# A change to a kernel

A Trainium2 kernel in raw Bass. Each change is traced through the code before it is run; then its result is given, and at the end why.

## The inputs

From the reference program:

~~~python
kernel_name = 'mk_perceiver_d1_seqx_r8_8704a6'
~~~

The reference program's inputs, by name, type and shape:

~~~text
x: float32 [1, 64, 256]
ctx_2048: float32 [1, 6272, 256]
L0_xattn_Wq: float32 [256, 256]
L0_xattn_Wk: float32 [256, 256]
L0_xattn_Wv: float32 [256, 256]
L0_attn_wq_codes: float32 [256, 2048]
L0_attn_wq_scales: float32 [8, 2048]
L0_attn_bq: float32 [2048]
L0_attn_wk_codes: float32 [256, 2048]
L0_attn_wk_scales: float32 [8, 2048]
L0_attn_bk: float32 [2048]
L0_attn_wv_codes: float32 [256, 2048]
L0_attn_wv_scales: float32 [8, 2048]
L0_attn_bv: float32 [2048]
L0_attn_wo_codes: float32 [2048, 256]
L0_attn_wo_scales: float32 [64, 256]
L0_attn_bo: float32 [256]
L0_ffn_gate_w: float32 [8, 256]
L0_ffn_gate_bias: float32 [8]
L0_ffn_shared_gw: float32 [704, 256]
L0_ffn_shared_dw: float32 [256, 352]
L0_ffn_up_w: float32 [8, 352, 256]
L0_ffn_down_w: float32 [8, 256, 176]
~~~

## The kernel

This version passes the check below. Parts that the changes do not touch are left out, as marked.

~~~python
from contextlib import ExitStack
import concourse.bass as bass
from concourse import mybir
F32 = mybir.dt.float32
F32R = mybir.dt.float32r
F16 = mybir.dt.float16
U32 = mybir.dt.uint32
ACT = mybir.ActivationFunctionType
ALU = mybir.AluOpType
AX_X = mybir.AxisListType.X
P = 128
N = 64
D = 256
DC = D // P
M = 6272
T = M // P
XH, XD = 32, 8
PAIRS = XH // 2
TERMS = 3
ROWS = TERMS * XD
RT = P // 4
KC = XH * RT // P
RG = P // RT
VW = 2 * XD + 1
CT = 32
CG = P // CT
HALF = N * XH // 2
SH, SD = 16, 128
HJ = SH // 2
HB = HJ // 2
FEAT = SH * SD
QB = 32
WS = 1024
RING = 4
NSL = DC * FEAT // WS
NB = D // QB
NQKV = 3 * NSL
UNITS = 4 * NSL
EARLY, LATE = 3, 14
# ... lines 40 to 54 stand in the diff
    def __init__(self, i, c):
        self.i, self.c = i, c
    def ahead(self, k):
        return Tile(self.i, self.c + k)
    def exists(self):
        return self.i is not None or 0 <= self.c < T
    def slot(self, n):
        return self.c % n
    def count(self, per=1, plus=0):
        at = per * self.c + plus
# ... lines 65 to 78 stand in the diff
    for c in range(LOOP1, LAST + 1):
        body(Tile(None, c))
def wait(engine, semaphore, count):
    if count is not None:
        engine.wait_ge(semaphore, count)
def perceiver(nc, x, ctx_t, xwq, xwkv, codes, scales, wo_scales, qkv_bias, bo, gate_w, gate_bias,
              up_w, down_w, eye, expert_ids, out):
    with ExitStack() as stack:
        def sb(name, shape, dt=F32):
            return stack.enter_context(nc.sbuf_tensor(name, shape, dt))
# ... lines 89 to 91 left out
        def ready(name):
            if name not in once:
                once[name] = sem(name)
            return once[name]
# ... lines 96 to 99 left out
        eps_rms = sb("eps_rms", [P, 1])
        x_sb = sb("x_sb", [N, D])
        wq_sb = sb("wq_sb", [P, DC, D])
        wkv_f = sb("wkv_f", [P, DC, 2 * D])
        wkv_hi = sb("wkv_hi", [P, DC, 2 * D], F32R)
        wkv_lo = sb("wkv_lo", [P, DC, 2 * D], F32R)
        w_all = sb("w_all", [P, 4 * NSL, WS])
        s_ring = sb("s_ring", [P, RING, WS // DC])
        bias_t = sb("bias_t", [SD, 3, SH])
        bo_sb = sb("bo_sb", [N, D])
# ... lines 110 to 132 stand in the diff
        mv = sb("mv", [N, 2])
        rs = sb("rs", [N, 4])
        q_f = sb("q_f", [N, D])
        q_sq = sb("q_sq", [N, D])
        q_ss = sb("q_ss", [N, 3, XH])
        q_n = sb("q_n", [N, D])
        q_room = sb("q_room", [N, XH, RT], F16)
        o_sb = sb("o_sb", [P, CG * P])
        o_den = sb("o_den", [N, 2, PAIRS])
        o_cat = sb("o_cat", [N, PAIRS, 2, XD])
        x1 = sb("x1", [N, D])
        x1b, x2 = q_f, q_sq
        qk_sb = room[:, 0:FEAT].rearrange("p (w s n) -> p w s n", w=2, s=2)
        v_tok = room[:, FEAT:FEAT + 1024]
        pT = room[:, 3072:3584].rearrange("p (i m) -> p i m", m=P)
# ... lines 148 to 160 left out
        g_m1 = sb("g_m1", [P, E])
        g_m = sb("g_m", [P, E])
        g_w = sb("g_w", [P, E])
        g_sum = sb("g_sum", [P, 2])
        g_we = sb("g_we", [P, E // 2])
# ... lines 166 to 172 stand in the diff
        ps_qkT = [[ps[:, 6, :], ps[:, 0, :]], [ps[:, 7, :], ps[:, 1, :]]]
        ps_v = [ps[:, 4, :], ps[:, 5, :]]
        ps_s = [ps[:, 2 + s, 0:2 * P] for s in range(2)]
        ps_pT = [ps[:, 6 + s, 0:2 * P] for s in range(2)]
        ps_oTh = [[ps[:, 2 * s + b, 0:HB * N].rearrange("p (j n) -> p j n", n=N) for b in range(2)] for s in range(2)]
        ps_wo, ps_down = ps[:, 7, 0:D], ps[:, 6, 0:D]
        ctx_in = [sem(f"ctx_in{k}") for k in range(4)]
        ctx_hi_done, ctx_lo_done = sem("ctx_hi_done"), sem("ctx_lo_done")
        kv_mm, sq_done, ss_done = sem("kv_mm"), sem("sq_done"), sem("ss_done")
        ln_done, r_done, kn_done = sem("ln_done"), sem("r_done"), sem("kn_done")
        k1_done, k2_done, v_done = sem("k1_done"), sem("k2_done"), sem("v_done")
        keys_in = [sem(f"keys_in{k}") for k in range(4)]
        scores_mm, exp_done, pv_done = sem("scores_mm"), sem("exp_done"), sem("pv_done")
        unit_in = [sem(f"unit_in{u}") for u in range(UNITS)]
        unit_done = sem("unit_done")
        qk_mm, v_mm, q_out, k_out, v_out = sem("qk_mm"), sem("v_mm"), sem("q_out"), sem("k_out"), sem("v_out")
# ... lines 189 to 197 left out
        def key_part(tile, a):
            return key_parts(tile)[:, :, a, :]
        block = stack.enter_context(nc.Block())
        @block.sync
        def _(sp):
            sp.dma_start(x_sb[:], x).then_inc(ready("x_in"), 16)
            sp.dma_start(wkv_f[:, 1], xwkv[:, 1]).then_inc(ready("wkv_in1"), 16)
            def load(t):
                if t >= 4:
                    sp.wait_ge(ctx_hi_done, t - 3)
                    sp.wait_ge(ctx_lo_done, t - 3)
                sp.dma_start(ctx_f[:, t % 4], ctx_t[t]).then_inc(ctx_in[t % 4], 16)
            def turn(t):
                sp.wait_ge(k2_done, t + 1)
                if t >= 4:
                    sp.wait_ge(scores_mm, t - 3)
                rows = k12[:, t % 4].rearrange("p h w -> p (h w)")
                sp.dma_start_transpose(kT[:, t % 4], rows).then_inc(keys_in[t % 4], 16)
            def load_codes(u, half):
                cols = slice(half * 512, (half + 1) * 512)
                sp.dma_start(w_all[:, u, cols], codes[:, u, cols]).then_inc(unit_in[u], 16)
            def load_scales(u):
                if u < NQKV:
                    if u >= RING:
                        sp.wait_ge(unit_done, u - RING + 1)
                    sp.dma_start(s_ring[:, u % RING], scales[u].unsqueeze(0).to_broadcast(
                        [P // NB, NB, 512])).then_inc(unit_in[u], 16)
                else:
                    k = DC * (u % 2)
                    sp.wait_ge(unit_done, u - 1 if u >= LATE else NQKV - RING + k + DC)
# ... lines 228 to 241 stand in the diff
                if EARLY <= u < LATE and piece == 2:
                    load_scales(u)
# ... lines 244 to 271 stand in the diff
        @block.gpsimd
        def _(pool):
            pool.memset(zeros[:], 0.0).then_inc(ready("zeros"), 1)
            pool.memset(q_room[:, :, ROWS:RT], 0.0).then_inc(ready("pads"), 1)
            pool.memset(k12[:, :, :, ROWS:RT], 0.0).then_inc(ready("pads"), 1)
            pool.memset(v_sb[:, :, :, VW - 1], 1.0).then_inc(ready("v_ones"), 1)
            pool.wait_ge(ready("eye_in"), 16)
            nc.gpsimd.tensor_copy(ident16[:], ident[:]).then_inc(ready("ident16"), 1)
            def dequantise(u, piece):
                if piece == 0:
                    pool.wait_ge(unit_in[u], 3 * 16)
                w = w_all[:, u].rearrange("p (c n) -> p c n", c=DC)
                if u < NQKV:
                    scale = s_ring[:, u % RING].unsqueeze(1).to_broadcast([P, DC, WS // DC])
                else:
                    scale = s_ring[:, DC * (u % 2):DC * (u % 2) + DC]
                lo, hi = THIRDS[piece]
# ... lines 289 to 308 stand in the diff
            for u in range(LATE, UNITS):
                for piece in range(len(THIRDS)):
                    dequantise(u, piece)
        def layernorm_act(act, name):
            act.wait_ge(ready(name + "_stats"), 2)
            nc.scalar.activation(rs[:, 0:1], mv[:, 1:2], ACT.Ln, bias=eps_ln[0:N]).then_inc(ready(name + "_ln"), 1)
            act.wait_ge(ready(name + "_ln"), 1)
            nc.scalar.activation(rs[:, 1:2], rs[:, 0:1], ACT.Exp, scale=-0.5).then_inc(ready(name + "_r"), 1)
        @block.scalar
        def _(act):
# ... lines 319 to 321 left out
            act.dma_start(ctx_f[:, 0], ctx_t[0]).then_inc(ctx_in[0], 16)
            act.wait_ge(ready("eps_set"), 2)
            layernorm_act(act, "ln1")
            def rounded_weights(c):
                act.wait_ge(ready(f"wkv_in{c}"), 16)
                nc.scalar.activation(wkv_hi[:, c], wkv_f[:, c], ACT.Copy).then_inc(ready(f"wkv_hi{c}"), 1)
            rounded_weights(0)
            act.wait_ge(ctx_in[0], 16)
            nc.scalar.activation(ctx_hi[:, 0], ctx_f[:, 0], ACT.Copy).then_inc(ctx_hi_done, 1)
            rounded_weights(1)
            def queries_copied():
                act.wait_ge(ready("q_mm"), 1)
                nc.scalar.activation(q_f[:], ps[0:N, 0, 0:D], ACT.Copy).then_inc(ready("q_copied"), 1)
                act.wait_ge(ready("q_copied"), 1)
                nc.scalar.activation(q_sq[:], q_f[:], ACT.Square).then_inc(ready("q_sq"), 1)
            def queries_rms():
                act.wait_ge(ready("q_ss"), 1)
                nc.scalar.activation(q_ss[:, 1], q_ss[:, 0], ACT.Ln, bias=eps_rms[0:N],
# ... lines 340 to 373 stand in the diff
                nc.scalar.activation(qk_sb[:, 0, s], ps_qk[0][s], ACT.Copy).then_inc(q_out, 1)
                act.wait_ge(qk_mm, 2 * s + 2)
                nc.scalar.activation(qk_sb[:, 1, s], ps_qk[1][s], ACT.Copy).then_inc(k_out, 1)
            for s in range(2):
                pairs = slice(2 * s, 2 * s + 2)
                act.wait_ge(att_shifted, s + 1)
                nc.scalar.activation(s_p[:, pairs], s_p[:, pairs], ACT.Exp, scale=float(SD) ** -0.5).then_inc(att_exp, 1)
                act.wait_ge(v_mm, s + 1)
                nc.scalar.activation(v_tok[:, s * 512:(s + 1) * 512], ps_v[s], ACT.Copy).then_inc(v_out, 1)
                act.wait_ge(pT_mm, s + 1)
                nc.scalar.activation(pT[:, pairs], ps_pT[s].rearrange("p (i m) -> p i m", m=P),
                                     ACT.Copy).then_inc(pT_out, 1)
            layernorm_act(act, "ln3")
            act.wait_ge(ready("gate_mm"), 1)
            nc.scalar.activation(g_sc[:], ps[:, 6, 0:E], ACT.Sigmoid).then_inc(ready("gate_scores"), 1)
            def hidden_out(r):
                act.wait_ge(hT_mm, r + 1)
                nc.scalar.activation(heT[:, r], ps[0:HC, r, 0:2 * P].rearrange("p (s m) -> p s m", s=2),
                                     ACT.Copy).then_inc(hT_out, 1)
            for r in range(NR):
                act.wait_ge(up_mm, r + 1)
                nc.scalar.activation(sig[:, r], ps[:, r, 0:H], ACT.Sigmoid).then_inc(sig_done, 1)
# ... lines 396 to 399 left out
        def layernorm_dve(dve, name, src):
# ... lines 401 to 409 left out
            nc.vector.tensor_scalar(rs[:, 3:4], rs[:, 2:3], rs[:, 1:2], rs[:, 1:2], ALU.mult,
                                    ALU.mult).then_inc(newton, 1)
            dve.wait_ge(newton, 2)
            nc.vector.tensor_scalar(rs[:, 2:3], rs[:, 3:4], -0.5, 1.5, ALU.mult, ALU.add).then_inc(newton, 1)
            dve.wait_ge(newton, 3)
            nc.vector.tensor_scalar(rs[:, 3:4], rs[:, 2:3], rs[:, 1:2], None, ALU.mult).then_inc(newton, 1)
            dve.wait_ge(newton, 4)
            nc.vector.tensor_scalar(h_sb[:].rearrange("p (c r b) -> p b c r", c=DC, b=NB),
                                    src.rearrange("p (b c r) -> p b c r", b=NB, c=DC), mv[:, 0:1], rs[:, 3:4],
                                    ALU.subtract, ALU.mult).then_inc(ready(name + "_h"), 1)
        @block.vector
        def _(dve):
            nc.vector.memset(eps_ln[:], LN_EPS).then_inc(ready("eps_set"), 1)
# ... lines 423 to 435 stand in the diff
                nc.vector.tensor_reduce(q_ss[:, 0], q_sq[:].rearrange("p (h d) -> p h d", d=XD), AX_X,
                                        ALU.add).then_inc(ready("q_ss"), 1)
            def queries_split():
                dve.wait_ge(ready("q_r"), 1)
                nc.vector.scalar_tensor_tensor(
                    qn, q_f[:].rearrange("p (h d) -> p h d", d=XD), float(XD) ** -0.5,
                    q_ss[:, 2].unsqueeze(2).to_broadcast([N, XH, XD]), ALU.mult, ALU.mult).then_inc(
                    ready("q_n"), 1)
                dve.wait_ge(ready("q_n"), 1)
                for a in (0, 2):
                    nc.vector.tensor_copy(q_parts[:, :, a, :], qn).then_inc(ready("q_parts"), 1)
                dve.wait_ge(ready("q_parts"), 2)
                nc.vector.tensor_tensor(q_parts[:, :, 1, :], qn, q_parts[:, :, 0, :],
                                        ALU.subtract).then_inc(ready("q_parts"), 1)
            def queries_placed():
# ... lines 451 to 510 stand in the diff
            dve.wait_ge(ready("o_den"), 1)
            for h in range(2):
                nc.vector.tensor_tensor(
                    o_cat[:, :, h, :].rearrange("p (c f) d -> p f c d", f=2),
                    ps_oT[:, h, :, h * XD:(h + 1) * XD].rearrange("p (f c) d -> p f c d", f=2),
                    o_den[:, h].rearrange("p (f c) -> p f c", f=2).unsqueeze(3).to_broadcast([N, 2, KC, XD]),
                    ALU.mult).then_inc(ready("o_cat"), 1)
# ... lines 518 to 525 left out
            nc.vector.tensor_copy(hT[:], ps[:, 5, 0:DC * N].rearrange("p (c n) -> p c n", c=DC)).then_inc(
# ... lines 527 to 534 left out
            def shifted(s):
# ... lines 536 to 540 left out
                nc.vector.tensor_tensor(s_p[:, pairs], sc, s_max[:, pairs].unsqueeze(3).to_broadcast([P, 2, 2, N]),
                                        ALU.subtract).then_inc(att_shifted, 1)
# ... lines 543 to 614 left out
        def _(pe):
            def transpose_h(name):
                pe.wait_ge(ready(name + "_h"), 1)
                for c in range(DC):
                    last = nc.tensor.transpose(ps[:, 5, c * N:(c + 1) * N], h_sb[:, c * P:(c + 1) * P],
                                               ident[0:N, 0:N])
                last.then_inc(ready(name + "_hT_mm"), 1)
            def keep_busy(n, bank=3):
                for _ in range(n):
                    nc.tensor.matmul(ps[:, bank, :], zeros[:, 0:P], zeros[:], start=True, stop=True, skip_group_check=True)
            def contract(dst, rhs, **flags):
                for c in range(DC):
                    last = nc.tensor.matmul(dst, hT[:, c, :], rhs(c), start=(c == 0), stop=(c == DC - 1))
# ... lines 628 to 633 left out
            def queries_mm():
                pe.wait_ge(ready("wq_in"), 16)
                pe.wait_ge(ready("ln1_hT"), 1)
                contract(ps[0:N, 0, 0:D], lambda c: wq_sb[:, c, :]).then_inc(ready("q_mm"), 1)
            def queries_turned():
                pe.wait_ge(ready("q_parts"), 3)
                pe.wait_ge(ready("ident16"), 1)
                pe.wait_ge(ready("pads"), 2)
                flat = q_room[:].rearrange("p r w -> p (r w)")
                for c in range(KC):
                    last = nc.tensor.transpose(ps[:, 1, :].bitcast(F16)[:, c * N:(c + 1) * N],
                                               flat[:, c * P:(c + 1) * P], ident16[0:N, 0:N])
                last.then_inc(ready("qT_mm"), 1)
            def scores(t):
                if t.i is None and t.c == 0:
# ... lines 649 to 697 stand in the diff
                    at = g * P + h * N
                    last = nc.tensor.transpose(ps[0:N, h, g * P:(g + 1) * P], o_sb[:, at:at + N], ident[:])
            last.then_inc(ready("oT_cross"), 1)
            keep_busy(16)
# ... lines 702 to 708 stand in the diff
                                                w_all[:, 3 * (2 * b + s) + w, c * 512:(c + 1) * 512],
                                                start=(c == 0), stop=(c == DC - 1), skip_group_check=True)
                return last
            def turn_heads(w, s, copied, done):
                pe.wait_ge(copied, s + 1)
                for j in range(HB):
                    last = nc.tensor.transpose(ps_qkT[w][s][:, j * P:(j + 1) * P],
                                               qk_sb[:, w, s, j * SD:(j + 1) * SD], ident[:])
                last.then_inc(done, 1)
            def attend(s):
                pe.wait_ge(biased, 2 * s + 2)
                for j in range(s * HB, (s + 1) * HB):
                    a, i = j % 2, j // 2 % 2
                    for b in range(2):
                        at = (2 * i + b) * N
                        last = nc.tensor.matmul(ps_s[s][a * N:(a + 1) * N, at:at + N], qkT[:, 0, j, b],
                                                qkT[:, 1, j, b], start=True, stop=True, skip_group_check=True)
                last.then_inc(att_mm, 1)
            def turn_probs(s):
                pe.wait_ge(att_p, s + 1)
                for i in range(2):
                    last = nc.tensor.transpose(ps_pT[s][:, i * P:(i + 1) * P],
                                               s_p[:, 2 * s + i].rearrange("p b k -> p (b k)"), ident[:])
                last.then_inc(pT_mm, 1)
            def weigh(s):
                pe.wait_ge(v_out, s + 1)
                pe.wait_ge(pT_out, s + 1)
                for j in range(s * HB, (s + 1) * HB):
                    a, i = j % 2, j // 2
                    for b in range(2):
                        last = nc.tensor.matmul(ps_oTh[s][b][:, j % HB], v_tok[b * N:(b + 1) * N, j * SD:(j + 1) * SD],
                                                pT[b * N:(b + 1) * N, i, a * N:(a + 1) * N], start=True, stop=True,
                                                skip_group_check=True)
                last.then_inc(oT_mm, 1)
            wo = w_all[:, NQKV:].rearrange("p s (h n) -> p (s h) n", n=D)
            def join_heads(s):
                pe.wait_ge(oT_out, 2 * s + 2)
                for j in range(s * HB, (s + 1) * HB):
                    for b in range(2):
# ... lines 748 to 767 stand in the diff
            pe.wait_ge(pT_out, 2)
            pe.wait_ge(unit_done, UNITS)
            join_heads(0)
            join_heads(1).then_inc(ready("wo_mm"), 1)
            keep_busy(13)
            transpose_h("ln3")
            pe.wait_ge(ready("ln3_hT"), 1)
            for a in range(2):
                for c in range(DC):
                    last = nc.tensor.matmul(ps[a * N:(a + 1) * N, 6, 0:E], hT[:, c, :], gate_sb[:, c, :],
                                            start=(c == 0), stop=(c == DC - 1), skip_group_check=True)
            last.then_inc(ready("gate_mm"), 1)
            pe.wait_ge(ready("up_in"), NR * 16)
            def go_up(r):
                for c in range(DC):
                    for a in range(2):
                        last = nc.tensor.matmul(ps[a * N:(a + 1) * N, r, 0:2 * H], hT[:, c, :], up_sb[:, c, r, a],
                                                start=(c == 0), stop=(c == DC - 1), skip_group_check=True)
                last.then_inc(up_mm, 1)
            def turn_hidden(r):
                pe.wait_ge(hid_done, r + 1)
                for s in range(2):
                    last = nc.tensor.transpose(ps[0:HC, r, s * P:(s + 1) * P], hid[:, r, s * HC:(s + 1) * HC], ident[:])
                last.then_inc(hT_mm, 1)
            def go_down(r):
                pe.wait_ge(hT_out, r + 1)
                for s in range(2):
                    for a in range(2):
                        last = nc.tensor.matmul(ps_down[a * N:(a + 1) * N], heT[:, r, s, a * N:(a + 1) * N],
# ... lines 797 to 869 left out
~~~

## The check

Each version is built for the chip and then run in the instruction-level simulator with its race detector on. The run must end, and the outputs must be finite and agree with the reference within bounds. A version can fail by a data race, a semaphore race, a deadlock, NaN or inf, wrong values, a read of memory that it has not written, or a refusal by the build. The simulator fills memory that was never written with NaN and refuses most reads of bytes that still belong to an earlier tile.

## Change 1, to the kernel above

~~~diff
--- before.py
+++ after.py
@@ -40,15 +40,16 @@
 E, TOPK, H, HS = 8, 2, 176, 352
 HC = H // 2
 NR = E // 2 + 1
-U = 8
-PROJ, KV, TR, PV = 5, 4, 3, -1
-FIRST, LAST = -(PROJ + 1), T - PV
-HEAD = KV
-LOOP0 = 1 - PV
-ITERS = (T - PROJ - 1 - LOOP0) // U
+U = 12
+SPLIT, PROJ, KEYS = 7, 5, 4
+FIRST, LAST = -1, T
+HEAD = 4
+LOOP0 = 3
+ITERS = (T - SPLIT - LOOP0) // U
 LOOP1 = LOOP0 + ITERS * U
-LAG = 7
-DEQ_AT = [3 * u + 3 * max(0, u - NQKV + 1) for u in range(LATE)]
+BANKS, VALUES, PROBS = 3, 12, 3
+LOADED = 10
+DEQ_AT = [2 + 3 * u + (1, 2)[u - NQKV] if u >= NQKV else 2 + 3 * u for u in range(LATE)]
 THIRDS = ((0, 172), (172, 344), (344, 512))
 LN_EPS, RMS_EPS = 1e-5, 1e-6
 class Tile:
@@ -65,14 +66,21 @@
         if self.i is None:
             return at if at > 0 else None
         return self.i * (U * per) + at
+    def is_odd(self):
+        return self.c % 2 == 1
+    def batch(self, plus=0):
+        if self.i is None and self.c < 2:
+            return self.c + 1 + plus if self.c + 1 + plus > 0 else None
+        at = self.c // 2 + 2 + plus
+        if self.i is None:
+            return at if at > 0 else None
+        return self.i * (U // 2) + at
     def landed(self):
         n = (self.c // 4 + 1) * 16
         return n if self.i is None else self.i * (16 * U // 4) + n
-def steps(engine, body, after):
+def steps(engine, body):
     for c in range(FIRST, LOOP0):
         body(Tile(None, c))
-        if c in after:
-            after[c]()
     with engine.Fori(0, ITERS) as i:
         for j in range(U):
             body(Tile(i, LOOP0 + j))
@@ -110,23 +118,23 @@
         gate_sb = sb("gate_sb", [P, DC, E])
         gb_sb = sb("gb_sb", [P, E])
         up_sb = sb("up_sb", [P, DC, NR, 2, 2 * H])
-        dn_sb = sb("dn_sb", [HC, NR, 2, 2, D])
         ctx_f = sb("ctx_f", [P, 4, DC, P])
         ctx_hi = sb("ctx_hi", [P, 2, DC, P], F32R)
         ctx_lo = sb("ctx_lo", [P, 2, DC, P], F32R)
         k_sq = sb("k_sq", [P, 2, D])
-        k_ss = sb("k_ss", [P, 2, XH])
-        k_ln = sb("k_ln", [P, 2, XH])
-        k_r = sb("k_r", [P, 2, XH])
+        k_ss = sb("k_ss", [P, 2, 2, XH])
+        k_ln = sb("k_ln", [P, 2, 2, XH])
+        k_r = sb("k_r", [P, 2, 2, XH])
         k_n = sb("k_n", [P, 2, D])
         k12 = sb("k12", [P, 4, XH, RT], F16)
-        v_flat = sb("v_flat", [P, 8 * PAIRS * VW])
-        v_sb = v_flat[:].rearrange("p (s r v) -> p s r v", s=8, r=PAIRS)
+        late = sb("late", [P, NR * 4 * D])
+        dn_sb = late[0:HC, :].rearrange("p (r a s d) -> p r a s d", r=NR, a=2, s=2)
+        v_sb = late[:, 0:VALUES * PAIRS * VW].rearrange("p (s r v) -> p s r v", s=VALUES, r=PAIRS)
         kT = sb("kT", [P, 4, KC, P], F16)
         qT = sb("qT", [P, KC, N], F16)
         zeros = sb("zeros", [P, 512], F16)
-        room = sb("room", [P, 4 * HALF])
-        probs = room[:, 0:4 * HALF].rearrange("p (s g n) -> p s g n", s=2, g=RG)
+        room = sb("room", [P, PROBS * 2 * HALF])
+        probs = room[:].rearrange("p (s g n) -> p s g n", s=PROBS, g=RG)
         h_sb = sb("h_sb", [N, D])
         hT = sb("hT", [P, DC, N])
         bn = sb("bn", [N, 6])
@@ -166,7 +174,7 @@
         sig, act_g, hid = (room[:, k * NR * H:(k + 1) * NR * H].rearrange("p (r n) -> p r n", n=H) for k in range(3))
         heT = room[0:HC, 3 * NR * H:3 * NR * H + 2 * NR * P].rearrange("p (r s m) -> p r s m", r=NR, s=2)
         ps = stack.enter_context(nc.psum_tensor("ps", [P, 8, 512], F32))
-        ps_kv = [ps[:, 4, :], ps[:, 5, :]]
+        ps_kv = [ps[:, 4, :], ps[:, 5, :], ps[:, 7, :]]
         ps_o = ps[:, 6, :]
         ps_oT = ps[0:N, 0:2, :].rearrange("p s (r v) -> p s r v", v=CT)
         ps_qk = [[ps[:, 0, :], ps[:, 2, :]], [ps[:, 1, :], ps[:, 3, :]]]
@@ -228,14 +236,12 @@
                     sp.dma_start(s_ring[:, k:k + DC].rearrange("p c n -> p (c n)"),
                                  wo_scales[u - NQKV].unsqueeze(0).to_broadcast(
                                      [QB, P // QB, WS])).then_inc(unit_in[u], 16)
-            def load_early(t):
-                u = t - (LAG - EARLY)
-                if u >= 0:
-                    for half in range(2):
-                        load_codes(u, half)
-                    load_scales(u)
-            def load_piece(t):
-                u, piece = divmod(t - LAG, 4)
+            def load_unit(u):
+                for half in range(2):
+                    load_codes(u, half)
+                load_scales(u)
+            def load_piece(p):
+                u, piece = divmod(p, 4)
                 u += EARLY
                 if EARLY <= u < LATE and piece < 2:
                     load_codes(u, piece)
@@ -244,28 +250,41 @@
                 if u < EARLY + len(small) and piece == 3:
                     dst, src = small[u - EARLY]
                     sp.dma_start(dst, src).then_inc(ready("small_in"), 16)
-            def load_round(r):
+            def load_up(r):
                 sp.dma_start(up_sb[:, :, r], up_w[:, :, r]).then_inc(ready("up_in"), 16)
+            def load_down(r):
                 sp.dma_start(dn_sb[:, r], down_w[:, r]).then_inc(ready("down_in"), 16)
             small = ((bias_t[:], qkv_bias), (bo_sb[:], bo.to_broadcast([N, D])), (gate_sb[:], gate_w),
                      (gb_sb[:], gate_bias.to_broadcast([P, E])), (iota[:], expert_ids))
             sp.dma_start(wq_sb[:], xwq).then_inc(ready("wq_in"), 16)
-            load(1)
-            for t in range(2, T + LAG):
-                if t >= LAG:
-                    turn(t - LAG)
-                if t < T:
-                    load(t)
-                if t < LAG:
-                    load_early(t)
-                else:
-                    load_piece(t)
+            for t in range(1, 5):
+                load(t)
+            load_unit(0)
+            load(5)
+            load(6)
+            turn(0)
+            load_unit(1)
+            load(7)
+            load(8)
+            turn(1)
+            load_unit(2)
+            turn(2)
+            turn(3)
+            for a in range(-1, T - PROJ, 2):
+                for k in range(2):
+                    if a + LOADED + k < T:
+                        load(a + LOADED + k)
+                    load_piece(a + 1 + k)
+                for k in range(2):
+                    if a + PROJ + k < T:
+                        turn(a + PROJ + k)
             for u in range(LATE, UNITS):
-                for half in range(2):
-                    load_codes(u, half)
-                load_scales(u)
+                load_unit(u)
             for r in range(NR):
-                load_round(r)
+                load_up(r)
+            sp.wait_ge(pv_done, T)
+            for r in range(NR):
+                load_down(r)
             sp.wait_ge(ready("y"), 1)
             sp.dma_start(out, x_sb[:]).then_inc(ready("out_written"), 16)
             sp.wait_ge(ready("out_written"), 16)
@@ -289,20 +308,32 @@
                 done = nc.gpsimd.tensor_tensor(w[:, :, lo:hi], w[:, :, lo:hi], scale[:, :, lo:hi], ALU.mult)
                 if piece == len(THIRDS) - 1:
                     done.then_inc(unit_done, 1)
+            def context_low(k):
+                t = Tile(None, k)
+                pool.wait_ge(ctx_hi_done, k + 1)
+                nc.gpsimd.tensor_tensor(ctx_lo[:, t.slot(2)], ctx_f[:, t.slot(4)],
+                                        ctx_hi[:, t.slot(2)].bitcast(F32), ALU.subtract).then_inc(ctx_lo_done, 1)
+            def keys_low(k):
+                t = Tile(None, k)
+                pool.wait_ge(k1_done, k + 1)
+                nc.gpsimd.tensor_tensor(key_part(t, 2), k_n[:, t.slot(2)].rearrange("p (h d) -> p h d", d=XD),
+                                        key_part(t, 0), ALU.subtract).then_inc(k2_done, 1)
+            context_low(0)
+            context_low(1)
+            context_low(2)
+            keys_low(0)
+            context_low(3)
+            context_low(4)
+            keys_low(1)
+            context_low(5)
+            keys_low(2)
+            keys_low(3)
             for c in range(FIRST, LAST + 1):
-                t = Tile(None, c)
-                split, keys = t.ahead(PROJ + 1), t.ahead(TR)
-                if split.exists():
-                    wait(pool, ctx_hi_done, split.count(plus=1))
-                    nc.gpsimd.tensor_tensor(ctx_lo[:, split.slot(2)], ctx_f[:, split.slot(4)],
-                                            ctx_hi[:, split.slot(2)].bitcast(F32),
-                                            ALU.subtract).then_inc(ctx_lo_done, 1)
-                if keys.exists():
-                    wait(pool, k1_done, keys.count(plus=1))
-                    nc.gpsimd.tensor_tensor(
-                        key_part(keys, 2),
-                        k_n[:, keys.slot(2)].rearrange("p (h d) -> p h d", d=XD),
-                        key_part(keys, 0), ALU.subtract).then_inc(k2_done, 1)
+                for k in range(2):
+                    if c % 2 == 1 and c + SPLIT + k < T:
+                        context_low(c + SPLIT + k)
+                    if c % 2 == 0 and c + KEYS + k < T:
+                        keys_low(c + KEYS + k)
                 for u, first in enumerate(DEQ_AT):
                     if first <= c < first + len(THIRDS):
                         dequantise(u, c - first)
@@ -340,34 +371,59 @@
                                      scale=1.0 / XD).then_inc(ready("q_ln"), 1)
                 act.wait_ge(ready("q_ln"), 1)
                 nc.scalar.activation(q_ss[:, 2], q_ss[:, 1], ACT.Exp, scale=-0.5).then_inc(ready("q_r"), 1)
-            def exps(t, half):
+            def squares(r):
+                wait(act, kv_mm, r.count(plus=1))
+                wait(act, ss_done, r.count(plus=-1))
+                nc.scalar.activation(k_sq[:, r.slot(2)], ps_kv[r.slot(BANKS)][:, 0:D], ACT.Square).then_inc(sq_done, 1)
+            def values_first(r):
+                nc.scalar.activation(
+                    v_sb[:, r.slot(VALUES), :, 0:2 * XD],
+                    ps_kv[r.slot(BANKS)][:, D:2 * D].rearrange("p (r v) -> p r v", v=2 * XD),
+                    ACT.Copy).then_inc(v_done, 1)
+            def keys_rms(r, first, last):
+                a = r.slot(4) // 2
+                wait(act, ss_done, r.count(plus=1))
+                nc.scalar.activation(k_ln[:, a, first:last + 1], k_ss[:, a, first:last + 1], ACT.Ln, bias=eps_rms[:],
+                                     scale=1.0 / XD).then_inc(ln_done, 1)
+                wait(act, ln_done, r.batch())
+                wait(act, kn_done, r.count(plus=-3 - last))
+                nc.scalar.activation(k_r[:, a, first:last + 1], k_ln[:, a, first:last + 1], ACT.Exp,
+                                     scale=-0.5).then_inc(r_done, 1)
+            def exps(t):
                 wait(act, scores_mm, t.count(plus=1))
-                wait(act, pv_done, t.count(2, half - 3))
-                banks = slice(2 * half, 2 * half + 2)
-                nc.scalar.activation(probs[:, t.slot(2), banks].rearrange("p g n -> p (g n)"),
-                                     ps[:, banks, :].rearrange("p g n -> p (g n)"), ACT.Exp).then_inc(exp_done, 1)
+                wait(act, pv_done, t.count(plus=1 - PROBS))
+                nc.scalar.activation(probs[:, t.slot(PROBS)].rearrange("p g n -> p (g n)"),
+                                     ps[:, 0:RG, :].rearrange("p g n -> p (g n)"), ACT.Exp).then_inc(exp_done, 1)
+            first = [Tile(None, k) for k in range(HEAD)]
+            squares(first[0])
+            keys_rms(first[0], 0, 0)
+            queries_copied()
+            values_first(first[0])
+            squares(first[1])
+            queries_rms()
+            keys_rms(first[1], 1, 1)
+            values_first(first[1])
+            squares(first[2])
+            values_first(first[2])
+            squares(first[3])
+            values_first(first[3])
+            keys_rms(first[3], 0, 1)
             def step(t):
-                if t.exists():
-                    exps(t, 0)
-                r = t.ahead(KV)
-                if r.exists():
-                    a = r.slot(2)
-                    wait(act, kv_mm, r.count(plus=1))
-                    wait(act, ss_done, r.count(plus=-1))
-                    nc.scalar.activation(k_sq[:, a], ps_kv[a][:, 0:D], ACT.Square).then_inc(sq_done, 1)
-                if r.i is None and 0 <= r.c < HEAD:
-                    nc.scalar.activation(v_sb[:, r.slot(8), :, 0:2 * XD], ps_kv[r.slot(2)][:, D:2 * D].rearrange("p (r v) -> p r v", v=2 * XD),
-                                         ACT.Copy).then_inc(v_done, 1)
-                if t.exists():
-                    exps(t, 1)
-                if r.exists():
-                    wait(act, ss_done, r.count(plus=1))
-                    nc.scalar.activation(k_ln[:, a], k_ss[:, a], ACT.Ln, bias=eps_rms[:],
-                                         scale=1.0 / XD).then_inc(ln_done, 1)
-                    wait(act, ln_done, r.count(plus=1))
-                    wait(act, kn_done, r.count(plus=-1))
-                    nc.scalar.activation(k_r[:, a], k_ln[:, a], ACT.Exp, scale=-0.5).then_inc(r_done, 1)
-            steps(act, step, {-4: queries_copied, -3: queries_rms})
+                if t.i is None and t.c == FIRST:
+                    exps(t.ahead(1))
+                elif t.exists() and not (t.i is None and t.c == 0):
+                    exps(t)
+                if t.is_odd():
+                    for r in (t.ahead(PROJ), t.ahead(PROJ + 1)):
+                        if r.exists():
+                            squares(r)
+                else:
+                    r = t.ahead(KEYS)
+                    if r.ahead(1).exists():
+                        keys_rms(r.ahead(1), 0, 1)
+                    elif r.exists():
+                        keys_rms(r, 0, 0)
+            steps(act, step)
             layernorm_act(act, "ln2")
             for s in range(2):
                 act.wait_ge(qk_mm, 2 * s + 1)
@@ -423,13 +479,15 @@
             nc.vector.memset(eps_rms[:], RMS_EPS).then_inc(ready("eps_set"), 1)
             dve.wait_ge(ready("x_in"), 16)
             layernorm_dve(dve, "ln1", x_sb[:])
-            for c in range(DC):
+            def weights_low(c):
                 dve.wait_ge(ready(f"wkv_hi{c}"), 1)
                 nc.vector.tensor_tensor(wkv_lo[:, c], wkv_f[:, c], wkv_hi[:, c].bitcast(F32), ALU.subtract).then_inc(
                     ready(f"wkv_lo{c}"), 1)
+            weights_low(0)
             dve.wait_ge(ready("ln1_hT_mm"), 1)
             nc.vector.tensor_copy(hT[:], ps[:, 5, 0:DC * N].rearrange("p (c n) -> p c n", c=DC)).then_inc(
                 ready("ln1_hT"), 1)
+            weights_low(1)
             qn = q_n[:].rearrange("p (h d) -> p h d", d=XD)
             def queries_squared():
                 dve.wait_ge(ready("q_sq"), 1)
@@ -451,60 +509,72 @@
                 dve.wait_ge(ready("qT_mm"), 1)
                 nc.vector.tensor_copy(qT[:], ps[:, 1, :].bitcast(F16)[:, 0:KC * N].rearrange(
                     "p (c n) -> p c n", c=KC)).then_inc(ready("qT"), 1)
-            def split_context(t):
-                split = t.ahead(PROJ + 1)
-                if split.i is None and split.c == 0:
-                    return
-                if split.exists():
-                    a = split.slot(4)
-                    n = (split.c // 4 + 1) * 16
-                    dve.wait_ge(ctx_in[a], n if split.i is None else split.i * (16 * U // 4) + n)
-                    if split.i is None and split.c == 1:
-                        dve.wait_ge(ctx_hi_done, 1)
-                    wait(dve, kv_mm, split.count(plus=-1))
-                    nc.vector.tensor_copy(ctx_hi[:, split.slot(2)], ctx_f[:, a]).then_inc(ctx_hi_done, 1)
+            def split_context(split):
+                a = split.slot(4)
+                dve.wait_ge(ctx_in[a], split.landed())
+                if split.i is None and split.c == 1:
+                    dve.wait_ge(ctx_hi_done, 1)
+                wait(dve, kv_mm, split.count(plus=-1))
+                nc.vector.tensor_copy(ctx_hi[:, split.slot(2)], ctx_f[:, a]).then_inc(ctx_hi_done, 1)
             def keys_summed(r):
                 wait(dve, sq_done, r.count(plus=1))
-                wait(dve, ln_done, r.count(plus=-1))
-                nc.vector.tensor_reduce(k_ss[:, r.slot(2)], k_sq[:, r.slot(2)].rearrange(
+                wait(dve, ln_done, r.batch(-2))
+                nc.vector.tensor_reduce(k_ss[:, r.slot(4) // 2, r.slot(2)], k_sq[:, r.slot(2)].rearrange(
                     "p (h d) -> p h d", d=XD), AX_X, ALU.add).then_inc(ss_done, 1)
             def values_copied(r):
                 wait(dve, kv_mm, r.count(plus=1))
-                wait(dve, pv_done, r.count(2, -10))
+                wait(dve, pv_done, r.count(plus=1 - VALUES))
                 if r.i is None and r.c == HEAD:
                     dve.wait_ge(v_done, HEAD)
                 nc.vector.tensor_copy(
-                    v_sb[:, r.slot(8), :, 0:2 * XD],
-                    ps_kv[r.slot(2)][:, D:2 * D].rearrange("p (r v) -> p r v", v=2 * XD)).then_inc(v_done, 1)
+                    v_sb[:, r.slot(VALUES), :, 0:2 * XD],
+                    ps_kv[r.slot(BANKS)][:, D:2 * D].rearrange("p (r v) -> p r v", v=2 * XD)).then_inc(v_done, 1)
             def keys_scaled(r):
                 kn = k_n[:, r.slot(2)].rearrange("p (h d) -> p h d", d=XD)
-                wait(dve, r_done, r.count(plus=1))
+                wait(dve, r_done, r.batch())
                 wait(dve, k2_done, r.count(plus=-1))
                 nc.vector.tensor_tensor(
-                    kn, ps_kv[r.slot(2)][:, 0:D].rearrange("p (h d) -> p h d", d=XD),
-                    k_r[:, r.slot(2)].unsqueeze(2).to_broadcast([P, XH, XD]), ALU.mult).then_inc(kn_done, 1)
+                    kn, ps_kv[r.slot(BANKS)][:, 0:D].rearrange("p (h d) -> p h d", d=XD),
+                    k_r[:, r.slot(4) // 2, r.slot(2)].unsqueeze(2).to_broadcast([P, XH, XD]),
+                    ALU.mult).then_inc(kn_done, 1)
                 wait(dve, kn_done, r.count(plus=1))
                 back = r.ahead(-4)
                 if back.exists():
                     dve.wait_ge(keys_in[back.slot(4)], back.landed())
                 nc.vector.tensor_copy(key_parts(r)[:, :, 0:2, :], kn.unsqueeze(2).to_broadcast(
                     [P, XH, 2, XD])).then_inc(k1_done, 1)
+            first = [Tile(None, k) for k in range(HEAD + 2)]
+            split_context(first[1])
+            keys_summed(first[0])
+            split_context(first[2])
+            keys_scaled(first[0])
+            queries_squared()
+            split_context(first[3])
+            keys_summed(first[1])
+            queries_split()
+            keys_scaled(first[1])
+            split_context(first[4])
+            keys_summed(first[2])
+            queries_placed()
+            split_context(first[5])
+            keys_summed(first[3])
+            keys_scaled(first[2])
+            keys_scaled(first[3])
             def step(t):
-                r = t.ahead(KV)
-                if r.i is None and r.c < HEAD:
-                    if r.exists():
-                        keys_summed(r)
-                    split_context(t)
-                    if r.exists():
-                        keys_scaled(r)
+                if t.is_odd():
+                    for r in (t.ahead(PROJ), t.ahead(PROJ + 1)):
+                        if r.exists():
+                            values_copied(r)
+                            keys_summed(r)
+                    for split in (t.ahead(SPLIT), t.ahead(SPLIT + 1)):
+                        if split.exists():
+                            split_context(split)
                 else:
-                    split_context(t)
-                    if r.exists():
-                        keys_summed(r)
-                        values_copied(r)
-                        keys_scaled(r)
-            steps(dve, step, {-4: queries_squared, -3: queries_split, -2: queries_placed})
-            dve.wait_ge(pv_done, 2 * T)
+                    for r in (t.ahead(KEYS), t.ahead(KEYS + 1)):
+                        if r.exists():
+                            keys_scaled(r)
+            steps(dve, step)
+            dve.wait_ge(pv_done, T)
             nc.vector.tensor_copy(o_sb[:], ps_o).then_inc(ready("o_sb"), 1)
             dve.wait_ge(ready("oT_cross"), 1)
             nc.vector.reciprocal(o_den[:], ps_oT[:, :, :, VW - 1]).then_inc(ready("o_den"), 1)
@@ -649,49 +719,81 @@
                     pe.wait_ge(ready("qT"), 1)
                     pe.wait_ge(ready("v_ones"), 1)
                 pe.wait_ge(keys_in[t.slot(4)], t.landed())
-                wait(pe, exp_done, t.count(2))
+                wait(pe, exp_done, t.count())
                 for c in range(KC):
                     for g in range(RG):
                         rows = slice(g * RT, g * RT + ROWS)
                         last = nc.tensor.matmul(ps[:, g, c * N:(c + 1) * N], kT[rows, t.slot(4), c], qT[rows, c],
                                                 start=(c == 0), stop=(c == KC - 1), skip_group_check=True)
                 last.then_inc(scores_mm, 1)
-            def values(t, half):
-                wait(pe, exp_done, t.count(2, half + 1))
-                if half == 0:
-                    wait(pe, v_done, t.count(plus=1))
-                for c in range(KC):
-                    j, g = c % CG, 2 * half + c // CG
-                    last = nc.tensor.matmul(ps_o[CT * j:CT * j + VW, g * P:(g + 1) * P], v_sb[:, t.slot(8), 2 * c + half],
-                                            probs[:, t.slot(2), 2 * half:2 * half + 2, c * N:(c + 1) * N], start=False,
-                                            stop=False, skip_group_check=True)
+            def values(t):
+                wait(pe, exp_done, t.count(plus=1))
+                wait(pe, v_done, t.count(plus=1))
+                for half in range(2):
+                    for c in range(KC):
+                        j, g = c % CG, 2 * half + c // CG
+                        last = nc.tensor.matmul(ps_o[CT * j:CT * j + VW, g * P:(g + 1) * P],
+                                                v_sb[:, t.slot(VALUES), 2 * c + half],
+                                                probs[:, t.slot(PROBS), 2 * half:2 * half + 2, c * N:(c + 1) * N],
+                                                start=False, stop=False, skip_group_check=True)
                 last.then_inc(pv_done, 1)
+            def project(kv):
+                a = kv.slot(2)
+                bank = ps_kv[kv.slot(BANKS)]
+                wait(pe, v_done, kv.count(plus=1 - BANKS))
+                wait(pe, kn_done, kv.count(plus=1 - BANKS))
+                wait(pe, ctx_hi_done, kv.count(plus=1))
+                for c in range(DC):
+                    nc.tensor.matmul(bank, ctx_hi[:, a, c], wkv_hi[:, c], start=(c == 0), stop=False)
+                    nc.tensor.matmul(bank, ctx_hi[:, a, c], wkv_lo[:, c], start=False, stop=False)
+                wait(pe, ctx_lo_done, kv.count(plus=1))
+                for c in range(DC):
+                    last = nc.tensor.matmul(bank, ctx_lo[:, a, c], wkv_hi[:, c], start=False, stop=(c == DC - 1))
+                last.then_inc(kv_mm, 1)
+            def project_first():
+                pe.wait_ge(ctx_hi_done, 1)
+                for c in range(DC):
+                    pe.wait_ge(ready(f"wkv_hi{c}"), 1)
+                    nc.tensor.matmul(ps_kv[0], ctx_hi[:, 0, c], wkv_hi[:, c], start=(c == 0), stop=False)
+                pe.wait_ge(ctx_lo_done, 1)
+                for c in range(DC):
+                    nc.tensor.matmul(ps_kv[0], ctx_lo[:, 0, c], wkv_hi[:, c], start=False, stop=False)
+                for c in range(DC):
+                    pe.wait_ge(ready(f"wkv_lo{c}"), 1)
+                    last = nc.tensor.matmul(ps_kv[0], ctx_hi[:, 0, c], wkv_lo[:, c], start=False, stop=(c == DC - 1))
+                last.then_inc(kv_mm, 1)
+            project_first()
+            queries_mm()
+            project(Tile(None, 1))
+            project(Tile(None, 2))
+            queries_turned()
+            project(Tile(None, 3))
+            def drained(n):
+                pe.wait_ge(kn_done, T - 2)
+                pe.wait_ge(v_done, T - 2)
+                keep_busy(n, 5)
             def step(t):
-                pv, kv = t.ahead(PV), t.ahead(PROJ)
-                if t.exists():
+                ending = t.i is None and t.c > T - PROJ
+                if t.i is None and t.c == FIRST:
+                    scores(t.ahead(1))
+                elif t.exists() and not (t.i is None and t.c == 0):
                     scores(t)
-                for half in range(2):
-                    if pv.exists():
-                        values(pv, half)
-                if t.i is None and t.c >= T - PROJ:
-                    keep_busy(4, 7)
-                if kv.exists():
-                    wait(pe, ctx_hi_done, kv.count(plus=1))
-                    wait(pe, v_done, kv.count(plus=-1))
-                    wait(pe, kn_done, kv.count(plus=-1))
-                    a = kv.slot(2)
-                    for c in range(DC):
-                        if kv.i is None and kv.c == 0:
-                            pe.wait_ge(ready(f"wkv_hi{c}"), 1)
-                        nc.tensor.matmul(ps_kv[a], ctx_hi[:, a, c], wkv_hi[:, c], start=(c == 0), stop=False)
-                        if kv.i is None and kv.c == 0:
-                            pe.wait_ge(ready(f"wkv_lo{c}"), 1)
-                        nc.tensor.matmul(ps_kv[a], ctx_hi[:, a, c], wkv_lo[:, c], start=False, stop=False)
-                    wait(pe, ctx_lo_done, kv.count(plus=1))
-                    for c in range(DC):
-                        last = nc.tensor.matmul(ps_kv[a], ctx_lo[:, a, c], wkv_hi[:, c], start=False, stop=(c == DC - 1))
-                    last.then_inc(kv_mm, 1)
-            steps(pe, step, {-5: queries_mm, -2: queries_turned})
+                if ending:
+                    if t.c == T - PROJ + 2:
+                        values(t.ahead(-2))
+                    if t.c > T - PROJ + 1:
+                        values(t.ahead(-1))
+                    if t.c < T:
+                        drained(4)
+                elif t.is_odd():
+                    for kv in (t.ahead(PROJ), t.ahead(PROJ + 1)):
+                        if kv.exists():
+                            project(kv)
+                else:
+                    for pv in (t.ahead(-2), t.ahead(-1)):
+                        if pv.exists():
+                            values(pv)
+            steps(pe, step)
             pe.wait_ge(ready("o_sb"), 1)
             for h in range(2):
                 for g in range(CG):
@@ -702,7 +804,7 @@
             transpose_h("ln2")
             pe.wait_ge(ready("ln2_hT"), 1)
             pe.wait_ge(unit_done, NQKV)
-            def project(dst, w, s):
+            def project_heads(dst, w, s):
                 for c in range(DC):
                     for b in range(2):
                         last = nc.tensor.matmul(dst[b * N:(b + 1) * N], hT[:, c, :],
@@ -748,20 +850,20 @@
                         last = nc.tensor.matmul(ps_wo[b * N:(b + 1) * N], oT[:, b, j], wo[:, b * HJ + j],
                                                 start=(j == 0), stop=(j == HJ - 1), skip_group_check=True)
                 return last
-            project(ps_qk[0][0], 0, 0).then_inc(qk_mm, 1)
-            project(ps_qk[1][0], 1, 0).then_inc(qk_mm, 1)
+            project_heads(ps_qk[0][0], 0, 0).then_inc(qk_mm, 1)
+            project_heads(ps_qk[1][0], 1, 0).then_inc(qk_mm, 1)
             turn_heads(0, 0, q_out, att_qT)
-            project(ps_qk[0][1], 0, 1).then_inc(qk_mm, 1)
+            project_heads(ps_qk[0][1], 0, 1).then_inc(qk_mm, 1)
             turn_heads(1, 0, k_out, att_kT)
-            project(ps_qk[1][1], 1, 1).then_inc(qk_mm, 1)
+            project_heads(ps_qk[1][1], 1, 1).then_inc(qk_mm, 1)
             pe.wait_ge(q_out, 2)
             attend(0)
             turn_heads(0, 1, q_out, att_qT)
             turn_heads(1, 1, k_out, att_kT)
-            project(ps_v[0], 2, 0).then_inc(v_mm, 1)
+            project_heads(ps_v[0], 2, 0).then_inc(v_mm, 1)
             attend(1)
             turn_probs(0)
-            project(ps_v[1], 2, 1).then_inc(v_mm, 1)
+            project_heads(ps_v[1], 2, 1).then_inc(v_mm, 1)
             weigh(0)
             turn_probs(1)
             weigh(1)
~~~

### Trace

1. Hunks in order.
- Constants: U=12, T=49, FIRST=-1, LAST=49, LOOP0=3, ITERS=(49-7-3)//12=3, LOOP1=39, BANKS=3, VALUES=12, PROBS=3; DEQ_AT=2,5,…,35,39,43.
- `is_odd`, `batch` added; `steps` loses `after`.
- SBUF: k_ss/k_ln/k_r gain a pair axis; `late` aliases dn_sb and v_sb; `room` grows to 6144 columns.
- ps_kv gains bank 7.
- Sync: new load/turn order; load_down follows `pv_done` T.
- Pool: prologue, paired context_low/keys_low.
- Act: prologue, one exps per tile, paired RMS.
- DVE: weights_low split, prologue, paired steps.
- PE: values per tile, project on three banks, `drained` into bank 5.
- `project_heads` rename.

2. Shapes and slots. U=12 divides by 2, 3, 4 and 12, so slots are static in the loop. v_sb needs 12·16·17=3264 of late's 5·4·256=5120 columns. SBUF: +8192 B room, +768 B statistics, -8704 B v_flat; net +256 B. exps reads ps[:,0:4], 2048 elements, inside ScalarE's 4K PSUM limit; probs slot is 2048 columns. The Pool additions touch SBUF only.

3. batch. Increments of ln_done/r_done: tile 0→1, tile 1→2, tiles 2,3→3, tiles 4,5→4, tile 48→26. batch gives c+1 below 2, then c//2+2: tile 4→4, tile 48→26. In the loop it adds i·6. The counts agree.

4. Coverage. PE projects 0–3 first, then odd c=-1…43 gives (4,5)…(48); `ending` starts at c=45. values: even c=2…44 gives 0…43; c=46 gives 44, 45; c=47…49 give 46, 47, 48. pv_done reaches 49, as DVE and Sync wait. DVE splits 1–5, then (6,7)…(48) at c=41. The last loop trip has c=38, and c=37 splits 45, so all loop tiles exist.

5. Deadlock in the prologue?
- project(1) needs ctx_hi 2 and ctx_lo 2, both early.
- split(2) waits kv_mm 1 (project_first). split(3) waits kv_mm 2, after queries_squared, which needs q_mm; PE issues queries_mm before project(1).
- project(2) needs split(2). queries_turned needs queries_split, which follows keys_summed(1) and act queries_rms, after squares(1).
- project(3) needs v_done 1, kn_done 1, ctx_hi 4, and context_low(3), which follows keys_low(0) (k1_done 1). All are met.
- split(4) waits kv_mm 3; split(5) waits kv_mm 4 and load(5), which needs ctx_hi/lo 2.
- Sync: load(6) needs ctx_lo 3. load(7) needs ctx_lo 4. load(8) needs ctx_lo 5 (split(4)). turn(2) and turn(3) need keys_scaled(2,3), which need r_done 3 after keys_summed(3). None needs a later Sync instruction.

6. Deadlock in steady state? PE runs scores0, P4, P5 | scores1, P6, P7 | scores2, V0, V1 | scores3, P8, P9.
- P4 needs kn_done 2, v_done 2; P5 needs 3. Both come from prologues.
- P6 needs ctx_hi 7 (DVE c=-1, waits kv_mm 5 and load(6)) and kn_done 4.
- P7 needs kn_done 5: keys_scaled(4) at DVE c=0, needing keys_rms(5) at act c=0, needing squares(5) after P5. Act's exps(1) comes later.
- Sync a=-1: load(9) needs ctx_lo 6 (prologue). load(10) needs ctx_lo 7, Pool c=-1. turn(4) needs k2_done 5 and scores_mm 1. a=1: load(12) needs split(8) at DVE c=1, which follows values_copied(7) after P7; of Sync's turns scores3 needs only turn(3). turn(7) needs scores_mm 4.
- exps(3) waits pv_done 1; V0 precedes scores3. values_copied(12) at c=7 waits pv_done 1.
- Last: a=43 turns 48, needing keys_low(48) at Pool c=44 and scores_mm 45, both reachable before scores48.
- Dequantise: a unit u from 3 to 11 is loaded at a≈4(u-3)-1…+1 and used at c=2+3u. u=11: scales at p=34, a=33, used at c=35, waiting unit_done 8 (c=25). u=13: scales at p=42, a=41, waiting unit_done 12 (c=37), used at c=43. Sync a=41 follows turn(45), from Pool c=40; its load(51) is absent. No cycle.

7. Buffer reuse.
- ctx_hi slot: split(s) waits kv_mm s-1, meaning project(s-2) done; that project waited ctx_lo_done s-1, covering Pool's read.
- ctx_lo slot: context_low(k) waits ctx_hi_done k+1, which implies the same.
- k_sq: squares(r) waits ss_done r-1.
- k_n: waits k2_done r-1; keys_low(r-2) waited k1_done, covering the copy.
- k12: keys_in of r-4; keys_low(r) follows through k1_done.

8. k_ss overwrite: keys_summed(r) waits batch(-2). Tile 4 writes [0,0], read by Ln of tile 0: waits ln 2. Tile 5 writes [0,1]: ln 2. Tile 6: ln 3. Tile 48 waits 24, the pair 44,45. Closed.

9. k_r overwrite: `kn_done, r.count(plus=-3 - last)`. r=5, last=1 waits kn_done 1 only, but writes k_r[:,0,0:2], and keys_scaled(1) reads k_r[:,0,1] (kn_done 2). Is that unordered? keys_rms(5) first waits ss_done 6, from keys_summed(5), after values_copied(5) waiting kv_mm 6; P5 waited kn_done 3. That chain closes it. Generally r odd needs kn_done r-3, and project(r) waits r-2, reached through sq_done and ss_done. Tile 48 needs 45; project(48) waits 46.

10. k_ln overwrite: Ln for pair (4,5) writes k_ln[:,0], read by the earlier Exp on the same engine. ss_done 6 implies kn_done 3, and keys_scaled(2) waited r_done 3. Closed.

11. ps_kv banks. project(kv) waits v_done and kn_done kv-2, covering tile kv-3; squares is covered through r_done. Do two engines meet in one bank? The Trainium skill, "PSUM — Partial Sum Buffer", states that any two engines on one bank and quadrant collide, reads against reads and disjoint columns included.
- Prologue tile 0: act issues values_first(0), reading bank 4 columns D:2D, after keys_rms(0) and queries_copied. DVE keys_scaled(0) reads bank 4 columns 0:D after r_done 1, split(2) before it. values_first waits on nothing from DVE beyond q_mm; keys_scaled(0) does not wait v_done. Neither precedes the other. Likewise values_first(1) directly after keys_rms(1) against keys_scaled(1) on bank 5.
- Steady state: act squares(4) waits kv_mm 5 and ss_done 3; DVE values_copied(4) waits kv_mm 5, v_done 4, no sq_done. Both are released by the same increment and read bank 5 together.
- In the old code the order was `keys_summed(r)` then `values_copied(r)`, so sq_done ordered the DVE read after the Square; and the old head copy preceded the Ln, so r_done... the copy carried earlier position only. The new `values_copied(r)` before `keys_summed(r)` removes that wait for every tile from 4.

12. Bank 7 and bank 5 elsewhere. project(2) writes bank 7; the opening keep_busy calls are left out. project(1) writes bank 5, which DVE reads for hT; queries_mm waited ln1_hT before it. `drained` writes bank 5, last held by tile 46, after kn_done and v_done 47; tiles 47, 48 use banks 7, 4. Bank 1: queries_placed precedes scores0 through qT. queries_turned and q_f's bank 0 are covered by q_parts.

13. Semaphores. v_done passes from act to DVE under `v_done, HEAD`. load_down waits pv_done 49, which follows the v_ones memset and all copies. `room` reuse follows o_sb.

14. Weighing. No deadlock, space or value fault appears. The unordered pair is ScalarE Square and VectorE copy reading one PSUM bank for tiles 4–48, plus the prologue pairs on banks 4 and 5; no printed line orders them on any schedule. These are read-read accesses at disjoint columns, so the outcome hinges on the bank rule being applied; the skill counts them as collisions. The forecast is a PSUM bank conflict, with a pass as the alternative.

Verdict before the run: it fails with a data race (chance of passing: 42 in 100).

### Result

The version failed with a data race.

~~~text
PsumBankConflict: PSUM bank conflict (core 0): Activation READ(ps) and the earlier DVE READ(ps) both use PSUM bank 4, partitions 0-31, and nothing orders them: the earlier instruction is DVE instruction #16 and engine Activation is only synchronized with DVE instructions through #14.
Prior Instruction I-1071 : DVE TensorTensor wait:S[r_done]>=1 out=[dt.float32@k_n_set:[[512, 128], [1, 256]]] in=[dt.float32@ps_set+2048:[[4096, 128], [1, 256]], dt.float32@k_r_set:[[128, 128], [1, 32], [0, 8]]] op=AluOpType.mult  update:S[kn_done]++1
Current Instruction I-710 : ACT Activation out=[dt.float32@late_set:[[5120, 128], [17, 16], [1, 16]]] in=[dt.float32@ps_set+2304:[[4096, 128], [1, 256]], 0, 1, 0] func=ActivationFunctionType.Copy  update:S[v_done]++1
~~~

## Trying a fix

Step 11 found it: I-710 is `values_first(first[0])`, I-1071 `keys_scaled(first[0])`, released by `r_done` 1; neither awaits the other on bank 4. Its tile 1 and tile 4–48 pairs need order too. Placing copies before `keys_rms` and after `keys_summed` reuses existing waits.

~~~diff
--- before.py
+++ after.py
@@ -397,11 +397,11 @@
             first = [Tile(None, k) for k in range(HEAD)]
             squares(first[0])
+            values_first(first[0])
             keys_rms(first[0], 0, 0)
             queries_copied()
-            values_first(first[0])
             squares(first[1])
             queries_rms()
+            values_first(first[1])
             keys_rms(first[1], 1, 1)
-            values_first(first[1])
             squares(first[2])
             values_first(first[2])
@@ -565,6 +565,6 @@
                     for r in (t.ahead(PROJ), t.ahead(PROJ + 1)):
                         if r.exists():
+                            keys_summed(r)
                             values_copied(r)
-                            keys_summed(r)
                     for split in (t.ahead(SPLIT), t.ahead(SPLIT + 1)):
                         if split.exists():
~~~

`r_done` now follows each head copy, and `sq_done` r+1 precedes each later DVE copy, so all readers of a bank are ordered. Counts and space are unchanged. The Square needs only `kv_mm` and earlier sums, so the swap closes no wait cycle. A second fault hidden behind the first, in the left-out lines or the late phases, remains the main risk; a pass is likely. Chance of passing: 82 in 100.

The patched version stopped with an error in the simulator.

~~~text
ValueError: sem-ge-reg wait on semaphore #121 (pv_done) compares with register DVE_tmp_1190 = -3, which the hardware reads as unsigned 4294967293. A wait value must be between 0 and 2147483647.
~~~

### A second try, on top of the first

The run no longer reports the bank 4 conflict; another fault now shows. The message names `pv_done` and a DVE register holding -3. `values_copied` waits for `r.count(plus=1 - VALUES)`. `count` drops non-positive results only when `i` is None. The loop opens at c=3, so its first r is 8, and trip 0 gives 8+1-12=-3; r=9 and 10 would give -2 and -1. The change's `VALUES` 12 with `LOOP0` 3 set this off. One repair is a nonnegative count on trip 0 that still covers slot reuse later. Limiting `plus` to at least `-r.c` gives 12i for r.c 8 to 10, above the required 12i-3 to 12i-1. Slots and loop bounds stay. Other printed loop counts remain nonnegative: the nearest, `exps` at c=3, gives 1.

~~~diff
--- before.py
+++ after.py
@@ -524,5 +524,5 @@
             def values_copied(r):
                 wait(dve, kv_mm, r.count(plus=1))
-                wait(dve, pv_done, r.count(plus=1 - VALUES))
+                wait(dve, pv_done, r.count(plus=max(1 - VALUES, -r.c)))
                 if r.i is None and r.c == HEAD:
                     dve.wait_ge(v_done, HEAD)
~~~

Trip 0 now compares with 0 for tiles 8 to 11. On later trips tile 12i+8 waits for `pv_done` 12i, which PE reaches at step 12i, before project 12i+8 at step 12i+3, so the stricter wait closes no cycle. From r.c 11 on nothing changes. The remaining risk is a fault in the loop or tail that the early stop concealed; a pass is more likely than not. Chance of passing: 80 in 100.

The patched version passed the check.

The patched version passed, so both messages are gone; it was not run on a chip. The patch cures both faults: no new semaphore, bank order restored, and `-r.c` is the lowest constant that stays nonnegative on trip 0. Later trips wait up to three counts more than reuse needs. The Square and the DVE copy no longer overlap. The tile 1 and tile 4–48 moves were not tested alone. "needs only `kv_mm`" omits queue order: `exps` stands ahead.

## Why change 1 failed

The Trainium skill, "PSUM — Partial Sum Buffer", gives the rule, and the first message agrees: two engines on one bank and quadrant collide, even as two reads at disjoint columns. An overlap on a chip brings status 1004 and wrong reads (not run).

Before the change, the head copy was issued before the Exp that raises `r_done`, and `keys_summed(r)` put the `sq_done` wait ahead of `values_copied(r)`.

The second fault has its own rule, which the second message states: a wait value held in a register is read as unsigned, so a count below zero becomes a huge one. Unrolled tiles skip such a wait, but the `Fori` body here does not, because its one constant serves every trip. An offset in the loop thus has to be nonnegative on trip 0. Before the change, `r.count(2, -10)` met that: `LOOP0` was 2 and `KV` 4, so the first r was 6 and the count 2.

The trace in hindsight. Step 11 decided the first fault, naming the exact pair. One phrase there is false: "waits on nothing from DVE beyond q_mm". `q_mm` is raised by the PE, and ScalarE had already waited on DVE's `ss_done` 1 in `keys_rms`; the sum that this wait counts comes before the multiply in DVE's order, so the finding stands. Step 11 broke off on the old head copy, which was protected by preceding the Exp behind `r_done`. Step 14 listed tiles 4–48 first, yet the tile 0 pair is met first. The result settles its doubt: read against read at disjoint columns counts.

The trace missed the second fault. Step 6 took `values_copied(12)` with `pv_done` 1, which is right, but no step evaluated the same wait for the first loop tiles, 8 to 10, and step 14's "No deadlock, space or value fault appears" is false: by the second message the hardware would wait there for 4294967293, while `pv_done` only reaches 49. Step 12 rested on left-out `keep_busy` lines; step 13's `room` remark quoted no line.

To carry over. When a change reorders accesses of two engines to one PSUM bank and quadrant, list each bank's readers and writers and find the waits that order them, even for two reads or for disjoint columns. An access moved past the instruction that releases the other engine loses that order and, unless something else still orders the two, has to move back or needs another order, such as a wait. When ring depths, lead distances or loop bounds change, also evaluate each loop wait on trip 0: its count has to stay nonnegative.
